# A change to a kernel

A Trainium2 kernel in raw Bass. Each change is traced through the code before it is run; then its result is given, and at the end why.

## The inputs

From the reference program:

~~~python
kernel_name = 'mk_gnn_ffn_d4_gnn_r32_3b1894'
~~~

The reference program's inputs, by name, type and shape:

~~~text
x: float32 [256, 768]
src: int32 [8192]
dst: int32 [8192]
edge_type_34: int32 [8192]
L0_gnn_W1: float32 [768, 6144]
L0_gnn_a_src1: float32 [8, 768]
L0_gnn_a_dst1: float32 [8, 768]
L0_gnn_b1: float32 [6144]
L0_gnn_W2: float32 [6144, 768]
L0_gnn_a_src2: float32 [1, 768]
L0_gnn_a_dst2: float32 [1, 768]
L0_gnn_b2: float32 [768]
L0_ffn_fc1_w: float32 [96, 768]
L0_ffn_fc1_b: float32 [96]
L0_ffn_fc2_w: float32 [768, 96]
L0_ffn_fc2_b: float32 [768]
L0_ffn_gate_pair: float32 [6, 2, 768]
L0_ffn_atom_in_w: float32 [5, 96, 768]
L0_ffn_atom_in_b: float32 [5, 96]
L0_ffn_atom_out_w: float32 [5, 768, 96]
L0_ffn_atom_out_b: float32 [5, 768]
L0_ffn_balance_bias: float32 [6, 2]
L1_gnn_W1: float32 [768, 6144]
L1_gnn_a_src1: float32 [8, 768]
L1_gnn_a_dst1: float32 [8, 768]
L1_gnn_b1: float32 [6144]
L1_gnn_W2: float32 [6144, 768]
L1_gnn_a_src2: float32 [1, 768]
L1_gnn_a_dst2: float32 [1, 768]
L1_gnn_b2: float32 [768]
L1_ffn_W1: float32 [512, 768]
L1_ffn_b1: float32 [512]
L1_ffn_W2: float32 [768, 512]
L1_ffn_b2: float32 [768]
L1_ffn_Wo: float32 [768, 768]
L1_ffn_bo: float32 [768]
L1_ffn_gamma: float32 [768]
L1_ffn_beta: float32 [768]
L2_gnn_W: float32 [768, 768]
L2_gnn_b: float32 [768]
L2_ffn_router_w: float32 [768, 8]
L2_ffn_router_b: float32 [8]
L2_ffn_w1: float32 [8, 768, 64]
L2_ffn_w2: float32 [8, 768, 64]
L2_ffn_w3: float32 [8, 64, 768]
L3_gnn_W_rel: float32 [34, 768, 768]
L3_gnn_W_root: float32 [768, 768]
L3_gnn_b_rgcn: float32 [768]
L3_gnn_W_gcn: float32 [768, 768]
L3_gnn_b_gcn: float32 [768]
L3_ffn_Wr: float32 [768, 8]
L3_ffn_br: float32 [8]
L3_ffn_W1: float32 [8, 768, 96]
L3_ffn_b1: float32 [8, 96]
L3_ffn_W2: float32 [8, 96, 768]
L3_ffn_b2: float32 [8, 768]
L3_ffn_ln_g: float32 [768]
L3_ffn_ln_b: float32 [768]
~~~

## The kernel

This version passes the check below. Parts that the changes do not touch are left out, as marked.

~~~python
from contextlib import ExitStack, contextmanager
import numpy as np
import concourse.bass as bass
from concourse import mybir
FP32 = mybir.dt.float32
BF16 = mybir.dt.bfloat16
FP32R = mybir.dt.float32r
INT32 = mybir.dt.int32
UINT32 = mybir.dt.uint32
ALU = mybir.AluOpType
ACT = mybir.ActivationFunctionType
AX = mybir.AxisListType
P = 128
N = 256
M = N // P
D = 768
K = D // P
E = 8192
ET = E // P
G = 4
RING = 3
HEADS = 8
REL = 34
HALF = D // 2
NONE = -1.0e30
LN_EPS = 1e-5
DUMP = REL * N
ROWS = DUMP + 2 * N
NCLS, ATOMS, FH = 6, 5, 96
INNER = 512
EXP2, HID2 = 8, 64
EXP3, HID3 = 8, 96
class Steps:
    def __init__(self, eng, sem):
        self.eng, self.sem, self.base, self.n = eng, sem, 0, 0
    def __call__(self, ins):
        ins.then_inc(self.sem, 1)
        self.n += 1
        self.eng.wait_ge(self.sem, self.base + self.n)
    @contextmanager
    def loop(self, first, last, each):
        before = self.n
        with self.eng.Fori(first, last) as i:
            self.base, self.n = (i - first) * each + before, 0
            yield i
            assert self.n == each, self.n
        self.base, self.n = 0, before + (last - first) * each
def gnn_ffn_kernel(nc, t):
    ctx = ExitStack()
    with ctx:
        def sb(name, shape, dt=FP32):
            return ctx.enter_context(nc.sbuf_tensor(name, shape, dt))
        def sem(name):
            return ctx.enter_context(nc.semaphore(name))
# ... lines 55 to 58 left out
        xT_hi = sb("xT_hi", [P, K, N], FP32R)
        xT_lo = sb("xT_lo", [P, K, N], FP32R)
        h_hi = sb("h_hi", [P, M, D], FP32R)
        h_lo = sb("h_lo", [P, M, D], FP32R)
        hid_hi = sb("hid_hi", [P, K, N], FP32R)
        hid_lo = sb("hid_lo", [P, K, N], FP32R)
# ... lines 65 to 93 left out
        first = sb("first", [P, G])
# ... lines 95 to 130 left out
        def batches(buf):
            return buf[:, 0:RING * G * N // 2].bitcast(BF16).rearrange("p (a g n) -> p a g n", a=RING, g=G)
        all_src, all_dst = batches(spare), batches(a_bc[:, :, :].rearrange("p a n -> p (a n)"))
        hrow = prob[0:FH + 1, 0, :]
        bank = [ctx.enter_context(nc.psum_tensor(f"bank{i}", [P, 512], FP32)) for i in range(8)]
        table = nc.dram_tensor("table", (ROWS, N), FP32, kind="Internal").ap()
# ... lines 137 to 140 left out
        w_used = sem("w_used")
# ... lines 142 to 154 left out
        ln_var, ln_std, ln_xn, ln_t, ln_high, ln_low = [sem("ln_" + s) for s in ("var", "std", "xn", "t", "high", "low")]
# ... lines 156 to 161 left out
        f_mm = [sem(f"ffn{s}_mm") for s in range(4)]
        f_act = [sem(f"ffn{s}_act") for s in range(4)]
        f_dve = [sem(f"ffn{s}_dve") for s in range(4)]
        g_mm, g_kept, g_high, g_low, g_out = [sem("gcn_" + s) for s in ("mm", "kept", "high", "low", "out")]
# ... lines 166 to 170 left out
        def nth(c):
            return c - 1 if c < C_GAT[1] else c - 3
        NTH_GAT = (0, 18)
        SHAPES = {C_FFN0: (P, (3, 3), (ATOMS + 1) * FH), C_FFN0 + 1: (FH + 1, (3, 3), D), C_FFN1: (P, (3, 3), INNER),
                  C_FFN1 + 1: (P, (3, 1), D), C_FFN2: (P, (3, 3), INNER), C_FFN2 + 1: (P, (3, 3), INNER),
                  C_FFN2 + 2: (P, (3, 1), D), C_FFN3 + 1: (HID3 + 1, (3, 3), D), C_FFN3 + 2: (HID3 + 1, (1, 1), D)}
        WHOLE = (P, (3, 3), D)
        def used(c):
            return c + 3
        NCONST = 7
        LD_MID = {1: 16 * 3, 2: 16 * 6, 3: 16 * 11}
        def row_tiles(dram, n):
            return dram.rearrange("(k p) n -> p k n", p=n)
        def flat(ap):
            return ap.rearrange("p a b -> p (a b)")
        NODE_BANKS = [[(3, 0, 512, 0), (5, 0, 256, 512)], [(6, 0, 512, 0), (7, 0, 256, 512)]]
        SUM_BANKS = [[(0, 0, 512, 0), (2, 0, 256, 512)], [(1, 0, 512, 0), (2, 256, 512, 512)]]
        HT3 = [[flat(ap[0:HID3 + 1, 2 * j:2 * j + 2, :]) for ap in (hid_hi, hid_lo)] for j in range(3)] + \
              [[ap[0:HID3 + 1, 0, 0:512] for ap in (h_hi, h_lo)]]
        ZT = [flat(ap[0:FH + 1, 2:6, :])[:, 0:ATOMS * P] for ap in (hid_hi, hid_lo)]
        REL_A = [alpha, prob]
        REL_T = [(hid_hi, hid_lo), (xT_hi, xT_lo)]
        block = ctx.enter_context(nc.Block())
        @block.sync
        def _(sp):
            sp.dma_start(x_sb[:, :, :], row_tiles(t["x"], P)).then_inc(ld_x, 16)
            for j, name in enumerate(("src", "dst", "edge_type_34")):
                sp.dma_start(edge_i[:, j, :], t[name]).then_inc(ld_edge, 16)
            def load(n, dram, shape=WHOLE):
                rows_, tiles, cols = shape
                even = rows_ - rows_ % 16
                for p in range(2):
                    part = row_tiles(dram, rows_)[:, p * tiles[0]:p * tiles[0] + tiles[p], :]
                    sp.wait_ge(w_high[p], n)
                    sp.wait_ge(w_low[p], n)
                    sp.dma_start(w_in[0:even, p, 0:tiles[p], 0:cols], part[0:even]).then_inc(w_full[p], 16)
                    if even < rows_:
                        sp.dma_start(w_in[even:rows_, p, 0:tiles[p], 0:cols], part[even:rows_]).then_inc(w_row[p], 16)
            def load_chunk(c, dram):
                load(nth(c), dram, SHAPES.get(c, WHOLE))
            def gat(layer):
                w1, w2, n0 = t[f"L{layer}_gnn_W1"], t[f"L{layer}_gnn_W2"], NTH_GAT[layer]
                load(n0 + 1, w1[:, 0:D])
                if layer == 0:
                    sp.wait_ge(zeroed, 1)
                    sp.dma_start(table.rearrange("(p t) n -> p t n", p=P),
                                 zrow[:, :].unsqueeze(1).to_broadcast([P, ROWS // P, N])).then_inc(cleared, 16)
                with sp.Fori(0, HEADS - 1) as h:
                    load(h * 2 + (n0 + 2), w1[:, bass.ds((h + 1) * D, D)])
                    load(h * 2 + (n0 + 3), w2[bass.ds(h * D, D), :])
                load(n0 + 2 * HEADS, w2[(HEADS - 1) * D:HEADS * D, :])
# ... lines 222 to 244 left out
        def _(pool):
# ... lines 246 to 249 left out
            pool.memset(hat[:, :], 1.0).then_inc(w_used, 2)
            pool.memset(first[:, :], 0.0).then_inc(b_taken, 1)
            for p in range(2):
                pool.memset(small[:, p:p + 1], 0.0).then_inc(w_high[p], 1)
# ... lines 254 to 266 left out
            def index(b):
                pool.wait_ge(e_added, b * (16 * G) + 16)
                pool.wait_ge(b_first, b + 1)
                step(pool.tensor_tensor(row_f[:, :], spill[:, bass.ds(b * G, G)], first[:, :], ALU.mult))
                step(pool.tensor_tensor(row_f[:, :], row_f[:, :], key[:, bass.ds(b * G, G)], ALU.add))
                pool.sem_inc(b_turn, 1)
                step(pool.tensor_copy(row_i[:, :], row_f[:, :]))
                pool.sem_inc(b_taken, 1)
            def add(b, g):
                pool.wait_ge(b_kept, b * 2 + (g // 2 + 1))
                pool.wait_ge(e_added, b * (16 * G) + (16 * g + 16))
                pool.sem_inc(b_turn, 1)
                pool.indirect_dma_start(
                    out=table, out_offset=bass.IndirectOffsetOnAxis(ap=row_i[:, g:g + 1], axis=0),
                    in_=rows[:, g, :], in_offset=None, compute_op=ALU.add).then_inc(e_added, 16)
            def batch(b):
                index(b)
                for g in range(G):
                    add(b, g)
            def gat(layer):
                c0, n0, b0 = C_GAT[layer], NTH_GAT[layer], layer * HEADS
                def head(h):
                    batch(h + (b0 - 1))
                with step.loop(1, HEADS - 1, 3) as h:
                    head(h)
                batch(HEADS - 2 + b0)
                batch(HEADS - 1 + b0)
# ... lines 294 to 296 left out
            pool.indirect_dma_start(
                out=table, out_offset=bass.IndirectOffsetOnAxis(ap=dump_i[:, :], axis=0),
                in_=zrow[:, :], in_offset=None, compute_op=ALU.add).then_inc(e_added, 16)
            for layer in range(2):
                gat(layer)
        @block.tensor
        def _(pe):
            def mm(out, lhsT, rhs, start=True, stop=True, **kw):
                return pe.matmul(out, lhsT, rhs, start=start, stop=stop, **kw)
            def mm3(outs, lhsT, start, stop, **kw):
                for a in range(2):
                    for out, rhs in outs:
                        for b in range(2 - a):
                            last = mm(out, lhsT[a], rhs[b], start and a + b == 0, stop and a == 1, **kw)
                return last
            def part(hi, lo, *idx):
                return hi[idx], lo[idx]
            def weights(n):
                for p in range(2):
                    pe.wait_ge(w_low[p], n + 1)
            def chunk(c):
                weights(nth(c))
            def seed(banks):
                for b in banks:
                    last = mm(bank[b][:, :], zero[:, 0:P], zero[:, :], True, False, skip_group_check=True)
                return last
            def transposed(i):
                for m in range(M):
                    pe.wait_ge(ln_xn, 2 * i + m + 1)
                    for j in range(3):
                        for k in (2 * j, 2 * j + 1):
                            last = pe.transpose(bank[3 + j][:, (k % 2) * N + m * P:(k % 2) * N + (m + 1) * P],
                                                xn[:, m, k * P:(k + 1) * P], ident[:, :])
                        if m == M - 1:
                            last.then_inc(ln_t, 1)
                pe.wait_ge(ln_low, 3 * i + 3)
            def nodes(m, banks, lhs, rhs):
                n = len(lhs)
                for k in range(n):
                    last = mm3([(bank[b][:, c0:c1], rhs(k, o, o + c1 - c0)) for (b, c0, c1, o) in banks[m]],
                               lhs[k], k == 0, k == n - 1)
                return last
            def add(m, lhs, rhs, end=False):
                n = len(lhs)
                for k in range(n):
                    last = mm3([(bank[b][:, c0:c1], rhs(k, o, o + c1 - c0)) for (b, c0, c1, o) in SUM_BANKS[m]],
                               lhs[k], False, end and k == n - 1, skip_group_check=True)
                return last
            def node_tile(hi, lo, m, ks):
                return [(hi[:, k, m * P:(m + 1) * P], lo[:, k, m * P:(m + 1) * P]) for k in range(ks)]
            def of_w(half, rows_=P):
                return lambda k, c0, c1: (w_hi[0:rows_, half, k, c0:c1], w_lo[0:rows_, half, k, c0:c1])
            def of_h(sm, c0, c1):
                return h_hi[:, sm, c0:c1], h_lo[:, sm, c0:c1]
            def batch_keys(b):
                pe.wait_ge(b_hot, b + 1)
                for g in range(G):
                    last = mm(bank[7][:, g * P:(g + 1) * P], ones[:, :], kdiag[:, g, :])
                last.then_inc(b_key, 1)
            def batch_rows(b, j, to=7):
                pe.wait_ge(b_same, b + 1)
                if j == 1 and to == 7:
                    pe.wait_ge(b_kept, b * 2 + 1)
                for g in range(2):
                    last = mm(bank[to][:, g * N:(g + 1) * N], same[:, 2 * j + g, :], osrc[:, 2 * j + g, :])
                last.then_inc(b_rows, 1)
            def spread(u):
                pe.wait_ge(scored, u + 1)
                for m in range(M):
                    last = mm(bank[7][:, m * P:(m + 1) * P], scal[:, m:m + 1].to_broadcast([P, P]), ident[:, :])
                last.then_inc(src_row, 1)
            def turn(u):
                pe.wait_ge(normed, u + 1)
                for sm in range(M):
                    for m in range(M):
                        last = pe.transpose(bank[7][:, sm * N + m * P:sm * N + (m + 1) * P], alpha[:, m, sm * P:(sm + 1) * P], ident[:, :])
                last.then_inc(aT_mm, 1)
            def parts_kept(u):
                pe.wait_ge(aT_low, u + 1)
                pe.wait_ge(h_low, u * 2 + 2)
            def gat(layer, between=lambda: None):
                c0, n0, b0 = C_GAT[layer], NTH_GAT[layer], layer * HEADS
                def up(h, n, first=False):
                    for m, banks in ((0, (5, 6)), (1, (3, 4))):
                        if not first:
                            pe.wait_ge(z_kept, (h + HEADS * layer) * 3 + (-2 if m == 0 else 0))
                        if m == 1:
                            between() if first else batch_rows(h + (b0 - 1), 0)
                        for k in range(K):
                            if m == 0 and k % 3 == 0:
                                pe.wait_ge(w_low[k // 3], n + 1)
                            last = mm3([(bank[banks[j]][:, 0:HALF], part(w_hi, w_lo, slice(0, P), 0, k, slice(j * HALF, (j + 1) * HALF)))
                                        for j in range(2)],
                                       part(xT_hi, xT_lo, slice(0, P), k, slice(m * P, (m + 1) * P)), k == 0, k == K - 1)
                        last.then_inc(*((h_mm, 1) if m == 0 else (w_used, 2 if first else 1)))
                    if not first:
                        batch_rows(h + (b0 - 1), 1)
                def down(h, n, i0, i1, last_head=False):
                    for i in range(i0, i1):
                        m, k = i // K, i % K
                        if m == 0 and k % 2 == 0:
                            pe.wait_ge(hid_low, (h + HEADS * layer) * 3 + (k // 2 + 1))
                        if m == 0 and k % 3 == 0:
                            pe.wait_ge(w_low[k // 3], n + 1)
                        last = mm3([(bank[b][:, c0_:c1], of_w(1)(k, o, o + c1 - c0_)) for (b, c0_, c1, o) in SUM_BANKS[m]],
                                   part(hid_hi, hid_lo, slice(0, P), k, slice(m * P, (m + 1) * P)), False,
                                   last_head and k == K - 1, skip_group_check=True)
                    if i1 == M * K:
                        last.then_inc(w_used, 2 if last_head else 1)
                def attend(h):
                    for j, b in enumerate((5, 3, 4)):
                        for k in (2 * j, 2 * j + 1):
                            for sm in range(M):
                                last = mm3([(bank[b][:, (k % 2) * N:(k % 2 + 1) * N], part(aT_hi, aT_lo, slice(0, P), sm))],
                                           of_h(sm, k * P, (k + 1) * P), sm == 0, sm == M - 1)
                        last.then_inc(att_mm, 1)
# ... lines 413 to 444 left out
            transposed(0)
            def count():
                def count_batch(b, a):
                    pe.wait_ge(e_hot, b + 1)
                    for g in range(G):
                        for m in range(M):
                            last = mm(bank[0][:, m * N:(m + 1) * N], all_dst[:, a, g, m * P:(m + 1) * P], all_src[:, a, g, :],
                                      False, False, skip_group_check=True)
                    last.then_inc(e_used, 1)
                with pe.Fori(0, ET // G // RING) as i:
                    for a in range(RING):
                        count_batch(i * RING + a, a)
                for a in range(ET // G % RING):
                    count_batch(ET // G // RING * RING + a, a)
                mm(bank[0][:, :], zero[:, 0:P], zero[:, :], False, True, skip_group_check=True).then_inc(e_cnt, 1)
            gat(0, count)
            transposed(1)
            chunk(C_FFN0)
            for k in range(K):
                last = mm3([(bank[3][0:FH, 0:N], part(xT_hi, xT_lo, slice(0, P), k))], of_w(0)(k, 0, FH), k == 0, k == K - 1)
            last.then_inc(f_mm[0], 1)
            for a in range(ATOMS):
                for k in range(K):
                    last = mm3([(bank[4][0:FH, a * NCLS:(a + 1) * NCLS], part(xT_hi, xT_lo, slice(0, P), k, slice(0, NCLS)))],
                               of_w(0)(k, (a + 1) * FH, (a + 2) * FH), k == 0, k == K - 1)
            last.then_inc(w_used, 1)
            pe.wait_ge(f_dve[0], 3)
            mm(bank[5][0:FH + 1, 0:2 * NCLS], ones[0:NCLS, 0:FH + 1], flat(wdiag[:, :, :])).then_inc(f_mm[0], 1)
            pe.wait_ge(f_dve[0], 7)
            chunk(C_FFN0 + 1)
            hid0 = [part(hid_hi, hid_lo, slice(0, FH + 1), 0, slice(m * P, (m + 1) * P)) for m in range(M)]
            nodes(0, NODE_BANKS, [hid0[0]] + [(ZT[0][:, d * P:(d + 1) * P], ZT[1][:, d * P:(d + 1) * P]) for d in range(ATOMS)],
                  of_w(1, FH + 1)).then_inc(f_mm[0], 1)
            nodes(1, NODE_BANKS, [hid0[1]], of_w(1, FH + 1)).then_inc(w_used, 1)
            transposed(2)
            gat(1)
            transposed(3)
            def columns(count, half, hi, lo, ks, first_bank, marks):
                for c in range(count):
                    for k in range(ks):
                        last = mm3([(bank[first_bank + c // 2][:, (c % 2) * N:(c % 2 + 1) * N], part(hi, lo, slice(0, P), k))],
                                   of_w(half)(k, c * P, (c + 1) * P), k == 0, k == ks - 1)
                    if c % 2:
                        last.then_inc(marks[c // 2], 1)
            chunk(C_FFN1)
            columns(INNER // P, 0, xT_hi, xT_lo, K, 3, (f_mm[1], w_used))
            pe.wait_ge(b_kept, 4 * HEADS)
            for sm in range(M):
                for m in range(M):
                    last = pe.transpose(bank[1][:, sm * N + m * P:sm * N + (m + 1) * P], cnt[:, 0, m, sm * P:(sm + 1) * P], ident[:, :])
            last.then_inc(e_cntT, 1)
            pe.wait_ge(f_dve[1], 2)
            chunk(C_FFN1 + 1)
            columns(K, 1, hid_hi, hid_lo, INNER // P, 5, (f_mm[1], f_mm[1], w_used))
            pe.wait_ge(f_dve[1], 5)
            chunk(C_FFN1 + 2)
            nodes(0, NODE_BANKS, node_tile(xT_hi, xT_lo, 0, K), of_w(0)).then_inc(f_mm[1], 1)
            nodes(1, NODE_BANKS, node_tile(xT_hi, xT_lo, 1, K), of_w(0)).then_inc(w_used, 1)
            def gcn(s, half, c):
                chunk(c)
                nodes(0, NODE_BANKS, node_tile(xT_hi, xT_lo, 0, K), of_w(half)).then_inc(g_mm, 1)
                nodes(1, NODE_BANKS, node_tile(xT_hi, xT_lo, 1, K), of_w(half)).then_inc(w_used, 1)
                pe.wait_ge(e_cntT_low, 1)
                pe.wait_ge(g_low, 2 * s + 2)
                for m in range(M):
                    nodes(m, NODE_BANKS, [part(cntT_hi, cntT_lo, slice(0, P), sm, slice(m * P, (m + 1) * P)) for sm in range(M)],
                          of_h).then_inc(g_out, 1)
            def router(s):
                pe.wait_ge(rw_low, s - 1)
                for m in range(M):
                    for k in range(K):
                        last = mm3([(bank[6][:, m * 8:(m + 1) * 8], part(rw_hi, rw_lo, slice(0, P), slice(k * 8, (k + 1) * 8)))],
                                   part(xT_hi, xT_lo, slice(0, P), k, slice(m * P, (m + 1) * P)), k == 0, k == K - 1)
                last.then_inc(f_mm[s], 1)
            transposed(4)
            gcn(0, 1, C_GCN2)
            transposed(5)
            router(2)
            for half, banks in ((0, (3, 4)), (1, (5, 7))):
                chunk(C_FFN2 + half)
                for m, b in enumerate(banks):
                    for k in range(K):
                        last = mm3([(bank[b][:, :], of_w(half)(k, 0, INNER))], part(xT_hi, xT_lo, slice(0, P), k, slice(m * P, (m + 1) * P)),
                                   k == 0, k == K - 1)
                last.then_inc(w_used, 1)
            pe.wait_ge(f_dve[2], 2)
            for j in range(2):
                for k in (2 * j, 2 * j + 1):
                    for m in range(M):
                        last = pe.transpose(bank[3 + j][:, (k % 2) * N + m * P:(k % 2) * N + (m + 1) * P],
                                            flat(neg_b[:, 2 * m:2 * m + 2, :])[:, k * P:(k + 1) * P], ident[:, :])
                last.then_inc(f_mm[2], 1)
            pe.wait_ge(f_dve[2], 4)
            chunk(C_FFN2 + 2)
            nodes(0, NODE_BANKS, node_tile(hid_hi, hid_lo, 0, INNER // P), of_w(0)).then_inc(f_mm[2], 1)
            nodes(1, NODE_BANKS, node_tile(hid_hi, hid_lo, 1, INNER // P), of_w(0)).then_inc(w_used, 1)
            transposed(6)
            seed((0, 1, 2))
            chunk(C_ROOT)
            add(0, node_tile(xT_hi, xT_lo, 0, K), of_w(1))
            add(1, node_tile(xT_hi, xT_lo, 1, K), of_w(1)).then_inc(w_used, 1)
            def turn_rel(r, half):
                pe.wait_ge(r_norm, r + 1)
                for sm in range(M):
                    for m in range(M):
                        last = pe.transpose(bank[7][:, sm * N + m * P:sm * N + (m + 1) * P], REL_A[half][:, m, sm * P:(sm + 1) * P], ident[:, :])
                last.then_inc(r_t, 1)
            def mean(r):
                pe.wait_ge(r_tlow, r + 1)
                for j in range(3):
                    for k in (2 * j, 2 * j + 1):
                        for sm in range(M):
                            last = mm3([(bank[3 + j][:, (k % 2) * N:(k % 2 + 1) * N], part(aT_hi, aT_lo, slice(0, P), sm))],
                                       of_h(sm, k * P, (k + 1) * P), sm == 0, sm == M - 1)
                    last.then_inc(r_mm, 1)
            def relation(r, half, ahead=True, end=False):
                if ahead:
                    turn_rel(r + 1, 1 - half)
                pe.wait_ge(r_low, r * 3 + 3)
                weights(r + nth(C_REL))
                add(0, node_tile(*REL_T[half], 0, K), of_w(half), end)
                if ahead:
                    mean(r + 1)
                add(1, node_tile(*REL_T[half], 1, K), of_w(half), end).then_inc(w_used, 1)
            turn_rel(0, 0)
            pe.wait_ge(x_low, 1)
# ... lines 571 to 580 left out
            chunk(C_FFN3)
            nodes(0, NODE_BANKS, node_tile(xT_hi, xT_lo, 0, K), of_w(1)).then_inc(f_mm[3], 1)
            pe.wait_ge(f_dve[3], 1)
            nodes(1, NODE_BANKS, node_tile(xT_hi, xT_lo, 1, K), of_w(1)).then_inc(w_used, 1)
            pe.wait_ge(f_dve[3], 3)
            for j in range(4):
                for e in (2 * j, 2 * j + 1):
                    for m in range(M):
                        last = pe.transpose(bank[3 + j][0:HID3 + 1, (e % 2) * N + m * P:(e % 2) * N + (m + 1) * P],
                                            ge[:, m, e, :], ident[:, :])
                last.then_inc(f_mm[3], 1)
            pe.wait_ge(f_dve[3], 7)
            chunk(C_FFN3 + 1)
# ... lines 594 to 599 left out
        def _(act):
# ... lines 601 to 606 left out
            act.dma_start(sbias[:, 10:16], t["L1_ffn_b2"]).then_inc(ld_const, 16)
            def row_bc(out, dram, mark):
                act.dma_start(out, dram.partition_broadcast(P)).then_inc(mark, 16)
            def load_heads(layer, h):
                for j, a in enumerate(("a_src1", "a_dst1")):
                    row_bc(a_bc[:, j, :], t[f"L{layer}_gnn_{a}"][bass.ds(h, 1), :].rearrange("a n -> (a n)"), ld_a)
            def load_last(layer):
                for j, a in enumerate(("a_src2", "a_dst2")):
                    row_bc(a_bc[:, j, :], t[f"L{layer}_gnn_{a}"][0, :], ld_a)
            def keep(out, ps, mark, func=ACT.Copy, **kw):
                act.activation(out, ps, func, **kw).then_inc(mark, 1)
            odd_rows = [0, 0]
            def high(n, free, half, shape=WHOLE):
                rows_, tiles, cols = shape
                act.wait_ge(w_used, free)
                for p in range(2):
                    act.wait_ge(w_full[p], n * 16)
                    if rows_ % 16:
                        odd_rows[p] += 16
                        act.wait_ge(w_row[p], odd_rows[p])
                    keep(w_hi[0:rows_, half, 3 * p:3 * p + tiles[p], 0:cols], w_in[0:rows_, p, 0:tiles[p], 0:cols], w_high[p])
            def high_chunk(c):
                high(nth(c), used(c - 2), c % 2, SHAPES.get(c, WHOLE))
            deviations = [0]
            def deviation(*tiles):
                for m in tiles:
                    deviations[0] += 1
                    act.wait_ge(ln_var, deviations[0])
                    keep(std[:, m:m + 1], mv[:, m, 1:2], ln_std, ACT.Sqrt, bias=LN_EPS)
            def transposed(i):
                for j in range(3):
                    act.wait_ge(ln_t, 3 * i + j + 1)
                    keep(flat(xT_hi[:, 2 * j:2 * j + 2, :]), bank[3 + j][:, :], ln_high)
            def attend(u, ahead):
                act.wait_ge(masked, u + 1)
                for m in range(M):
                    keep(prob[:, m, :], score[:, m, :], exped, ACT.Exp, bias=small[:, m:m + 1])
                ahead()
                act.wait_ge(aT_mm, u + 1)
                keep(flat(aT_hi[:, :, :]), bank[7][:, :], aT_high)
            def batch_rows(b, j, at=7):
                if j == 0:
                    act.wait_ge(e_added, b * (16 * G) + 16)
                act.wait_ge(b_rows, b * 2 + (j + 1))
                keep(flat(rows[:, 2 * j:2 * j + 2, :]), bank[at][:, :], b_kept)
            def gat(layer, after):
                c0, n0, b0 = C_GAT[layer], NTH_GAT[layer], layer * HEADS
                def head(h, ahead, first_head=False, last_head=False):
                    u = h + 9 * layer
                    for m, banks in ((0, (5, 6)), (1, (3, 4))):
                        if m == 0:
                            act.wait_ge(h_mm, h + (HEADS * layer + 1))
                        else:
                            act.wait_ge(w_used, h * 2 + used(c0))
                        for out, mark in ((h_sb, h_kept), (h_hi, h_high)):
                            for j in range(2):
                                keep(out[:, m, j * HALF:(j + 1) * HALF], bank[banks[j]][:, 0:HALF], mark)
                        if not first_head:
                            batch_rows(h + (b0 - 1), m)
                    if not last_head:
                        high(h * 2 + (n0 + 2), h * 2 + (c0 + 3), 0)
                    attend(u, ahead)
                    n2 = n0 + 2 * HEADS if last_head else h * 2 + (n0 + 3)
                    if last_head:
                        high(n2, h * 2 + (c0 + 4), 1)
                    a = (h + HEADS * layer) * 3
                    for j, b in enumerate((5, 3, 4)):
                        act.wait_ge(att_mm, a + (j + 1))
                        for k in (2 * j, 2 * j + 1):
                            last = act.activation(z_b[:, k, :], bank[b][:, (k % 2) * N:(k % 2 + 1) * N], ACT.Identity,
                                                  bias=b1_head[:, k:k + 1])
                        last.then_inc(z_kept, 1)
                    for j in range(3):
                        act.wait_ge(z_neg, a + (j + 1))
                        keep(neg_b[:, 2 * j:2 * j + 2, :], neg_b[:, 2 * j:2 * j + 2, :], z_exp, ACT.Exp)
                    if not last_head:
                        high(n2, h * 2 + (c0 + 4), 1)
                    for j in range(3):
                        act.wait_ge(elu, a + (j + 1))
                        keep(hid_hi[:, 2 * j:2 * j + 2, :], neg_b[:, 2 * j:2 * j + 2, :], hid_high)
                head(0, lambda: load_heads(layer, 1), first_head=True)
                with act.Fori(1, HEADS - 1) as h:
                    head(h, lambda: load_heads(layer, h + 1))
                head(HEADS - 1, lambda: load_last(layer), last_head=True)
                high(nth(c0 + 18), c0 + 17, 0, SHAPES.get(c0 + 18, WHOLE))
                act.wait_ge(w_used, used(c0 + 17))
                for out, mark in ((h_sb, h_kept), (h_hi, h_high)):
                    for m in range(M):
                        for (b, c0_, c1, o) in SUM_BANKS[m]:
                            keep(out[:, m, o:o + c1 - c0_], bank[b][:, c0_:c1], mark)
                attend(HEADS + 9 * layer, after)
                high_chunk(c0 + 19)
# ... lines 699 to 715 left out
            keep(gate[:, 24:26], gate[:, 22:24], f_act[0], ACT.Exp)
            act.wait_ge(f_mm[0], 1)
            keep(hrow[0:FH, :], bank[3][0:FH, 0:N], f_act[0], ACT.Gelu, bias=sbias[0:FH, 0:1])
            act.wait_ge(w_used, used(C_FFN0))
# ... lines 720 to 738 left out
            for c in range(INNER // P):
                act.wait_ge(*((f_mm[1], 1) if c < 2 else (w_used, used(C_FFN1))))
                for out in (z_b, hid_hi):
                    keep(out[:, c, :], bank[3 + c // 2][:, (c % 2) * N:(c % 2 + 1) * N], f_act[1], ACT.Relu,
# ... lines 743 to 748 left out
            for c in range(K):
                act.wait_ge(*((f_mm[1], 2 + c // 2) if c < 4 else (w_used, used(C_FFN1 + 1))))
                for out in (neg_b, xT_hi):
                    keep(out[:, c, :], bank[5 + c // 2][:, (c % 2) * N:(c % 2 + 1) * N], f_act[1], ACT.Identity,
# ... lines 753 to 756 left out
            def gcn(s, c):
                act.wait_ge(e_dinv, 1)
                for m in range(M):
                    act.wait_ge(*((g_mm, s + 1) if m == 0 else (w_used, used(c))))
                    for out, mark in ((h_sb, g_kept), (h_hi, g_high)):
                        for (b, c0, c1, o) in NODE_BANKS[m]:
                            keep(out[:, m, o:o + c1 - c0], bank[b][:, c0:c1], mark, scale=dinv[:, m:m + 1])
# ... lines 764 to 780 left out
            for j in range(2):
                act.wait_ge(f_mm[2], 2 + j)
                keep(flat(hid_hi[:, 2 * j:2 * j + 2, :]), bank[3 + j][:, :], f_act[2])
            high_chunk(C_ROOT)
            for m in range(M):
                act.wait_ge(*((f_mm[2], 4) if m == 0 else (w_used, used(C_FFN2 + 2))))
                for (b, c0, c1, o) in NODE_BANKS[m]:
                    keep(outb[:, m, o:o + c1 - c0], bank[b][:, c0:c1], f_act[2])
# ... lines 789 to 792 left out
            def load_counts(r, half):
                act.dma_start(ct[:, half, :, :], table[bass.ds(r * N, N), :].rearrange("(m p) n -> p m n", p=P))\
                   .then_inc(ld_ct[half], 16)
# ... lines 796 to 825 left out
            for j in range(4):
                act.wait_ge(f_mm[3], 3 + j)
                keep(HT3[j][0], bank[3 + j][0:HID3 + 1, :], f_act[3])
            deviation(0, 1)
        @block.vector
        def _(dve):
            step = Steps(dve, dve_step)
            add_, mul, mx = ALU.add, ALU.mult, ALU.max
            def tt(out, a, b, op):
                return dve.tensor_tensor(out, a, b, op)
            def ts(out, a, s1, op0, s2=None, op1=None):
                return dve.tensor_scalar(out, a, s1, s2, op0, op1) if op1 is not None else dve.tensor_scalar(out, a, s1, None, op0)
            def dot(out, a, b, acc, op0=mul, op1=add_):
                return dve.tensor_tensor_reduce(out=out, in0=a, in1=b, scale=1.0, scalar=0.0, op0=op0, op1=op1, accum_out=acc)
            def low_of(out, whole, high_, mark):
                tt(out, whole, high_.bitcast(FP32), ALU.subtract).then_inc(mark, 1)
            def low(n, half, shape=WHOLE):
                rows_, tiles, cols = shape
                for p in range(2):
                    dve.wait_ge(w_high[p], n + 1)
                    low_of(w_lo[0:rows_, half, 3 * p:3 * p + tiles[p], 0:cols], w_in[0:rows_, p, 0:tiles[p], 0:cols],
                           w_hi[0:rows_, half, 3 * p:3 * p + tiles[p], 0:cols], w_low[p])
            def low_chunk(c):
                low(nth(c), c % 2, SHAPES.get(c, WHOLE))
            moments_taken = [0]
            def moments(buf, m):
                for j in range(2):
                    last = dve.bn_stats(stats[:, m, j, :], buf[:, m, j * HALF:(j + 1) * HALF])
                step(last)
                dve.bn_aggr(mv[:, m, :], flat(stats[:, m, :, :])).then_inc(ln_var, 1)
                moments_taken[0] += 1
                dve.wait_ge(ln_std, moments_taken[0])
                step(dve.reciprocal(rstd[:, m:m + 1], std[:, m:m + 1]))
            def normalise(m):
                moments(x_sb, m)
                ts(xn[:, m, :], x_sb[:, m, :], mv[:, m, 0:1], ALU.subtract, rstd[:, m:m + 1], mul).then_inc(ln_xn, 1)
            def transposed(i):
                for j in range(3):
                    dve.wait_ge(ln_high, 3 * i + j + 1)
                    low_of(flat(xT_lo[:, 2 * j:2 * j + 2, :]), bank[3 + j][:, :], flat(xT_hi[:, 2 * j:2 * j + 2, :]), ln_low)
            def turned(i, bias=None):
                dve.wait_ge(ln_xn, 2 * i + 2)
                transposed(i)
                if bias is not None:
                    dve.wait_ge(ld_bias, 16 * (bias + 1))
                    for m in range(M):
                        last = tt(x_sb[:, m, :], x_sb[:, m, :], bias_bc[:, :], add_)
                    step(last)
            def scores(u, layer, ahead, together=False):
                dve.wait_ge(ld_a, u * 32 + 32)
                def h_parts(m):
                    dve.wait_ge(h_high, u * 4 + (2 * m + 2))
                    low_of(h_lo[:, m, :], h_sb[:, m, :], h_hi[:, m, :], h_low)
# ... lines 879 to 911 left out
            def batch_firsts(b):
                dve.wait_ge(b_key, b + 1)
                for g in range(G):
                    last = dve.tensor_scalar(same[:, g, :], bank[7][:, g * P:(g + 1) * P], key[:, bass.ds(b * G + g, 1)], None, ALU.is_equal)
                last.then_inc(b_same, 1)
                dve.wait_ge(b_same, b + 1)
                tt(kdiag[:, :, :], same[:, :, :], tril[:, :].unsqueeze(1).to_broadcast([P, G, P]), mul).then_inc(b_tri, 1)
                dve.wait_ge(b_tri, b + 1)
                dve.wait_ge(b_taken, b + 1)
                dve.tensor_reduce(first[:, :], kdiag[:, :, :], AX.X, mx).then_inc(b_first, 1)
            def gat(layer):
                c0, n0 = C_GAT[layer], NTH_GAT[layer]
                step(ts(flat(mask[:, :, :]), flat(cnt[:, layer, :, :]), 0.0, ALU.is_equal, NONE, mul))
                def head(h, first_head=False, last_head=False):
                    b = h + HEADS * layer
                    step(dve.tensor_copy(b1_head[:, :], b1c[:, layer, bass.ds(h * K, K)]))
                    scores(h + 9 * layer, layer, lambda: None if first_head or last_head else low(h * 2 + (n0 + 2), 0))
                    if first_head:
                        low(n0 + 2, 0)
                    for g in range(G):
                        dve.tensor_scalar(osrc[:, g, :], iota[:, :], edge_f[:, 0, bass.ds(b * G + g, 1)], None, ALU.is_equal)
                        last = dve.tensor_scalar(kdiag[:, g, :], ident[:, :], key[:, bass.ds(b * G + g, 1)], None, mul)
                    last.then_inc(b_hot, 1)
                    if last_head:
                        low(n0 + 2 * HEADS, 1)
                    a = (h + HEADS * layer) * 3
                    for j in range(3):
                        dve.wait_ge(z_kept, a + (j + 1))
                        ts(flat(neg_b[:, 2 * j:2 * j + 2, :]), flat(z_b[:, 2 * j:2 * j + 2, :]), 0.0, ALU.min).then_inc(z_neg, 1)
                    for j in range(3):
                        dve.wait_ge(z_exp, a + (j + 1))
                        dve.scalar_tensor_tensor(flat(neg_b[:, 2 * j:2 * j + 2, :]), flat(neg_b[:, 2 * j:2 * j + 2, :]), -1.0,
                                                 flat(z_b[:, 2 * j:2 * j + 2, :]), add_, mx).then_inc(elu, 1)
                    if not last_head:
                        batch_firsts(b)
                    for j in range(3):
                        dve.wait_ge(hid_high, a + (j + 1))
                        low_of(hid_lo[:, 2 * j:2 * j + 2, :], neg_b[:, 2 * j:2 * j + 2, :], hid_hi[:, 2 * j:2 * j + 2, :], hid_low)
                    if last_head:
                        batch_firsts(b)
                    else:
                        low(h * 2 + (n0 + 3), 1)
                head(0, first_head=True)
                with step.loop(1, HEADS - 1, 9 + layer) as h:
                    head(h)
                head(HEADS - 1, last_head=True)
                low_chunk(c0 + 18)
                scores(HEADS + 9 * layer, layer, lambda: None, together=True)
                low_chunk(c0 + 19)
                for m in range(M):
                    dve.wait_ge(att2_mm, 2 * layer + m + 1)
                    step(to_stream(m))
                    normalise(m)
            def to_stream(m):
                for (b, c0, c1, o) in NODE_BANKS[m]:
                    last = tt(x_sb[:, m, o:o + c1 - c0], x_sb[:, m, o:o + c1 - c0], bank[b][:, c0:c1], add_)
                return last
# ... lines 969 to 978 left out
            def one_hot(b, a):
                dve.wait_ge(e_used, b + 1)
                for g in range(G):
                    for j, out in ((0, all_src), (1, all_dst)):
                        last = dve.tensor_scalar(out[:, a, g, :], iota[:, :], edge_f[:, j, bass.ds(b * G + g, 1)], None, ALU.is_equal)
                last.then_inc(e_hot, 1)
# ... lines 985 to 1033 left out
            low_of(hid_lo[0:FH + 1, 0, :], hrow, hid_hi[0:FH + 1, 0, :], f_dve[0])
            dve.wait_ge(f_mm[0], 2)
            for d, n0, dn, s0, ds_, cnt_, r in [(3, 0, 2, 0, 1, 3, 0), (4, 1, 2, 0, 1, 3, 0)] + \
                    [(l, 2 * l, 1, 3, 1, 2, 1) for l in range(3)]:
# ... lines 1038 to 1043 left out
            low(NTH_GAT[1] + 1, 0)
            dve.wait_ge(f_mm[0], 3)
            step(to_stream(0))
            normalise(0)
# ... lines 1048 to 1052 left out
            def plus_beta():
                for m in range(M):
                    last = tt(x_sb[:, m, :], x_sb[:, m, :], beta_bc[:, :], add_)
                step(last)
            def affine_out(m, bias):
                for (b, c0, c1, o) in NODE_BANKS[m]:
                    if bias:
                        last = tt(h_sb[:, m, o:o + c1 - c0], bank[b][:, c0:c1], hbias_bc[:, o:o + c1 - c0], add_)
                    else:
                        last = dve.tensor_copy(h_sb[:, m, o:o + c1 - c0], bank[b][:, c0:c1])
                step(last)
                moments(h_sb, m)
                step(dve.scalar_tensor_tensor(h_sb[:, m, :], h_sb[:, m, :], mv[:, m, 0:1], gamma_bc[:, :], ALU.subtract, mul))
                return dve.scalar_tensor_tensor(x_sb[:, m, :], h_sb[:, m, :], rstd[:, m:m + 1], x_sb[:, m, :], mul, add_)
# ... lines 1067 to 1082 left out
            for m in range(M):
                dve.wait_ge(*((f_mm[1], 4) if m == 0 else (w_used, used(C_FFN1 + 2))))
                step(affine_out(m, True))
                normalise(m)
            def gcn_low(s):
                for m in range(M):
                    dve.wait_ge(g_kept, 4 * s + 2 * m + 2)
                    dve.wait_ge(g_high, 4 * s + 2 * m + 2)
                    low_of(h_lo[:, m, :], h_sb[:, m, :], h_hi[:, m, :], g_low)
                dve.wait_ge(rw_high, s + 1)
                low_of(rw_lo[:, :], rw[:, :], rw_hi[:, :], rw_low)
            def gcn_out(s):
                for m in range(M):
                    dve.wait_ge(g_out, 2 * s + m + 1)
                    for (b, c0, c1, o) in NODE_BANKS[m]:
                        xs = x_sb[:, m, o:o + c1 - c0]
                        last = dve.scalar_tensor_tensor(xs, bank[b][:, c0:c1], dinv[:, m:m + 1], xs, mul, add_)
                    step(last)
                    normalise(m)
# ... lines 1102 to 1107 left out
            def bc(ap):
                return ap.to_broadcast([P, M, 8])
            i8 = iota8[:, :].unsqueeze(1).to_broadcast([P, M, 8])
            def first_max(p, o):
                step(dve.tensor_reduce(lg[:, o, :, 0], lg[:, p, :, :], AX.X, mx))
                step(tt(lg[:, o + 1, :, :], lg[:, p, :, :], bc(lg[:, o, :, 0:1]), ALU.is_equal))
                step(tt(lg[:, o + 1, :, :], lg[:, o + 1, :, :], i8, mul))
                step(dve.tensor_reduce(lg[:, o + 2, :, 0], lg[:, o + 1, :, :], AX.X, ALU.min))
                step(tt(lg[:, o + 3, :, :], i8, bc(lg[:, o + 2, :, 0:1]), ALU.is_equal))
            def route(s):
                dve.wait_ge(f_mm[s], 1)
                step(tt(lg[:, 0, :, :], bank[6][:, 0:M * 8].rearrange("p (m e) -> p m e", m=M),
                        rb[:, :].unsqueeze(1).to_broadcast([P, M, 8]), add_))
                step(dve.tensor_reduce(lg[:, 15, :, 0], lg[:, 0, :, :], AX.X, mx))
                tt(lg[:, 1, :, :], lg[:, 0, :, :], bc(lg[:, 15, :, 0:1]), ALU.subtract).then_inc(f_dve[s], 1)
                dve.wait_ge(f_act[s], 1)
                step(dve.tensor_reduce(lg[:, 15, :, 1], lg[:, 2, :, :], AX.X, add_))
                step(dve.reciprocal(lg[:, 15, :, 2], lg[:, 15, :, 1]))
                step(tt(lg[:, 3, :, :], lg[:, 2, :, :], bc(lg[:, 15, :, 2:3]), mul))
# ... lines 1127 to 1150 left out
            def shares(half, landed):
                dve.wait_ge(ld_ct[half], landed)
                step(dve.tensor_reduce(small[:, 0:M], ct[:, half, :, :], AX.X, add_))
                step(ts(small[:, 2:4], small[:, 0:M], 1.0, mx))
                step(dve.reciprocal(small[:, 4:6], small[:, 2:4]))
                for m in range(M):
                    last = ts(REL_A[half][:, m, :], ct[:, half, m, :], small[:, 4 + m:5 + m], mul)
                last.then_inc(r_norm, 1)
# ... lines 1159 to 1192 left out
            for m in range(M):
                dve.wait_ge(*((f_mm[3], 2) if m == 0 else (w_used, used(C_FFN3))))
                for (b, c0, c1, o) in NODE_BANKS[m]:
                    last = tt(h_sb[:, m, o:o + c1 - c0], bank[b][:, c0:c1], hbias_bc[:, o:o + c1 - c0], add_)
# ... lines 1197 to 1208 left out
            for m in range(M):
                dve.wait_ge(w_used, used(C_FFN3 + 1 + m))
                affine_out(m, False).then_inc(out_ready, 1)
                dve.wait_ge(out_ready, m + 1)
def kernel(**inputs):
# ... lines 1214 to 1217 left out
    def put(name, v):
        arrays[name] = np.ascontiguousarray(v)
# ... lines 1220 to 1248 left out
    for name, v in arrays.items():
        t[name] = nc.dram_tensor(name, v.shape, mybir.dt.from_np(v.dtype), kind="ExternalInput").ap()
    t["out"] = nc.dram_tensor("out", (N, D), FP32, kind="ExternalOutput").ap()
# ... lines 1252 to 1255 left out
~~~

## The check

Each version is built for the chip and then run in the instruction-level simulator with its race detector on. The run must end, and the outputs must be finite and agree with the reference within bounds. A version can fail by a data race, a semaphore race, a deadlock, NaN or inf, wrong values, a read of memory that it has not written, or a refusal by the build. The simulator fills memory that was never written with NaN and refuses most reads of bytes that still belong to an earlier tile.

## Change 1, to the kernel above

~~~diff
--- before.py
+++ after.py
@@ -329,16 +329,22 @@
                                                 xn[:, m, k * P:(k + 1) * P], ident[:, :])
                         if m == M - 1:
                             last.then_inc(ln_t, 1)
-                pe.wait_ge(ln_low, 3 * i + 3)
-            def nodes(m, banks, lhs, rhs):
+            def pair(mark, before, k):
+                if k % 2 == 0:
+                    pe.wait_ge(mark, before + k // 2 + 1)
+            def nodes(m, banks, lhs, rhs, mark=None, before=0):
                 n = len(lhs)
                 for k in range(n):
+                    if mark is not None:
+                        pair(mark, before, k)
                     last = mm3([(bank[b][:, c0:c1], rhs(k, o, o + c1 - c0)) for (b, c0, c1, o) in banks[m]],
                                lhs[k], k == 0, k == n - 1)
                 return last
-            def add(m, lhs, rhs, end=False):
+            def add(m, lhs, rhs, end=False, mark=None, before=0):
                 n = len(lhs)
                 for k in range(n):
+                    if mark is not None:
+                        pair(mark, before, k)
                     last = mm3([(bank[b][:, c0:c1], rhs(k, o, o + c1 - c0)) for (b, c0, c1, o) in SUM_BANKS[m]],
                                lhs[k], False, end and k == n - 1, skip_group_check=True)
                 return last
@@ -385,6 +391,8 @@
                         for k in range(K):
                             if m == 0 and k % 3 == 0:
                                 pe.wait_ge(w_low[k // 3], n + 1)
+                            if m == 0 and first:
+                                pair(ln_low, 6 * layer, k)
                             last = mm3([(bank[banks[j]][:, 0:HALF], part(w_hi, w_lo, slice(0, P), 0, k, slice(j * HALF, (j + 1) * HALF)))
                                         for j in range(2)],
                                        part(xT_hi, xT_lo, slice(0, P), k, slice(m * P, (m + 1) * P)), k == 0, k == K - 1)
@@ -461,6 +469,7 @@
             transposed(1)
             chunk(C_FFN0)
             for k in range(K):
+                pair(ln_low, 3, k)
                 last = mm3([(bank[3][0:FH, 0:N], part(xT_hi, xT_lo, slice(0, P), k))], of_w(0)(k, 0, FH), k == 0, k == K - 1)
             last.then_inc(f_mm[0], 1)
             for a in range(ATOMS):
@@ -479,30 +488,30 @@
             transposed(2)
             gat(1)
             transposed(3)
-            def columns(count, half, hi, lo, ks, first_bank, marks):
+            def columns(count, half, hi, lo, ks, first_bank, marks, mark, before):
                 for c in range(count):
                     for k in range(ks):
+                        if c == 0:
+                            pair(mark, before, k)
                         last = mm3([(bank[first_bank + c // 2][:, (c % 2) * N:(c % 2 + 1) * N], part(hi, lo, slice(0, P), k))],
                                    of_w(half)(k, c * P, (c + 1) * P), k == 0, k == ks - 1)
                     if c % 2:
                         last.then_inc(marks[c // 2], 1)
             chunk(C_FFN1)
-            columns(INNER // P, 0, xT_hi, xT_lo, K, 3, (f_mm[1], w_used))
+            columns(INNER // P, 0, xT_hi, xT_lo, K, 3, (f_mm[1], w_used), ln_low, 9)
             pe.wait_ge(b_kept, 4 * HEADS)
             for sm in range(M):
                 for m in range(M):
                     last = pe.transpose(bank[1][:, sm * N + m * P:sm * N + (m + 1) * P], cnt[:, 0, m, sm * P:(sm + 1) * P], ident[:, :])
             last.then_inc(e_cntT, 1)
-            pe.wait_ge(f_dve[1], 2)
             chunk(C_FFN1 + 1)
-            columns(K, 1, hid_hi, hid_lo, INNER // P, 5, (f_mm[1], f_mm[1], w_used))
-            pe.wait_ge(f_dve[1], 5)
+            columns(K, 1, hid_hi, hid_lo, INNER // P, 5, (f_mm[1], f_mm[1], w_used), f_dve[1], 0)
             chunk(C_FFN1 + 2)
-            nodes(0, NODE_BANKS, node_tile(xT_hi, xT_lo, 0, K), of_w(0)).then_inc(f_mm[1], 1)
+            nodes(0, NODE_BANKS, node_tile(xT_hi, xT_lo, 0, K), of_w(0), f_dve[1], 2).then_inc(f_mm[1], 1)
             nodes(1, NODE_BANKS, node_tile(xT_hi, xT_lo, 1, K), of_w(0)).then_inc(w_used, 1)
             def gcn(s, half, c):
                 chunk(c)
-                nodes(0, NODE_BANKS, node_tile(xT_hi, xT_lo, 0, K), of_w(half)).then_inc(g_mm, 1)
+                nodes(0, NODE_BANKS, node_tile(xT_hi, xT_lo, 0, K), of_w(half), ln_low, 12 + 9 * s).then_inc(g_mm, 1)
                 nodes(1, NODE_BANKS, node_tile(xT_hi, xT_lo, 1, K), of_w(half)).then_inc(w_used, 1)
                 pe.wait_ge(e_cntT_low, 1)
                 pe.wait_ge(g_low, 2 * s + 2)
@@ -513,6 +522,8 @@
                 pe.wait_ge(rw_low, s - 1)
                 for m in range(M):
                     for k in range(K):
+                        if m == 0:
+                            pair(ln_low, 15 + 9 * (s - 2), k)
                         last = mm3([(bank[6][:, m * 8:(m + 1) * 8], part(rw_hi, rw_lo, slice(0, P), slice(k * 8, (k + 1) * 8)))],
                                    part(xT_hi, xT_lo, slice(0, P), k, slice(m * P, (m + 1) * P)), k == 0, k == K - 1)
                 last.then_inc(f_mm[s], 1)
@@ -534,14 +545,13 @@
                         last = pe.transpose(bank[3 + j][:, (k % 2) * N + m * P:(k % 2) * N + (m + 1) * P],
                                             flat(neg_b[:, 2 * m:2 * m + 2, :])[:, k * P:(k + 1) * P], ident[:, :])
                 last.then_inc(f_mm[2], 1)
-            pe.wait_ge(f_dve[2], 4)
             chunk(C_FFN2 + 2)
-            nodes(0, NODE_BANKS, node_tile(hid_hi, hid_lo, 0, INNER // P), of_w(0)).then_inc(f_mm[2], 1)
+            nodes(0, NODE_BANKS, node_tile(hid_hi, hid_lo, 0, INNER // P), of_w(0), f_dve[2], 2).then_inc(f_mm[2], 1)
             nodes(1, NODE_BANKS, node_tile(hid_hi, hid_lo, 1, INNER // P), of_w(0)).then_inc(w_used, 1)
             transposed(6)
             seed((0, 1, 2))
             chunk(C_ROOT)
-            add(0, node_tile(xT_hi, xT_lo, 0, K), of_w(1))
+            add(0, node_tile(xT_hi, xT_lo, 0, K), of_w(1), mark=ln_low, before=18)
             add(1, node_tile(xT_hi, xT_lo, 1, K), of_w(1)).then_inc(w_used, 1)
             def turn_rel(r, half):
                 pe.wait_ge(r_norm, r + 1)
~~~

### Trace

1. The hunks, in order.
 - (a) `transposed(i)` loses `pe.wait_ge(ln_low, 3 * i + 3)`. `pair` is added, and `nodes` and `add` take `mark` and `before`.
 - (b) `up` waits by pair on `ln_low` from 6 * layer, for m == 0 and `first`. It writes banks 5 and 6.
 - (c) FFN0's first product waits from 3 and writes bank 3.
 - (d) `columns` takes a mark: FFN1 from `ln_low` 9 (banks 3, 4), then from `f_dve[1]` 0 (banks 5, 6, 7). The third FFN1 product uses `f_dve[1]` from 2.
 - (e) `gcn` waits from 12 + 9 * s and writes banks 3 and 5 first.
 - (f) `router` waits from 15 + 9 * (s - 2) and writes bank 6.
 - (g) FFN2's last product waits on `f_dve[2]` from 2. The root `add` waits on `ln_low` from 18.

2. Counts. The vector engine's `transposed(i)` increments `ln_low` three times, after values 3i+1, 3i+2 and 3i+3. `pair` acts at k = 0, 2, 4 and waits for before+1, before+2, before+3. The bases are 0 and 6 for i = 0 and 2; 3 for i = 1; 9 for i = 3; 12 for i = 4; 15 for i = 5; 18 for i = 6. With s = 1 the gcn base is 21 (i = 7) and router(3) has 24 (i = 8). Every base matches, and no target exceeds the old one. Tiles k = 2j and 2j+1 of `xT_hi`/`xT_lo` are covered by the j-th increment, so the SBUF operands are ready when read.

3. What else did the removed wait protect? Transposed tiles for j = 0, 1, 2 sit in banks 3, 4, 5. ScalarE reads each with `keep(flat(xT_hi[...]), bank[3 + j][:, :], ln_high)`, and VectorE reads each with `low_of(..., bank[3 + j][:, :], ..., ln_low)`. The old wait for 3i+3 therefore released all three banks. The new first wait, 3i+1, releases only bank 3. So each consumer's first destination bank needs checking.

4. FFN0, FFN1 and router. FFN0 writes `bank[3]` after `ln_low` >= 4, when bank 3's readers are done. Bank 4 follows only after the k = 4 wait for 6. `columns` at first_bank 3 keeps c = 0 and 1 in bank 3. Its c = 0 pass reaches the wait for 12 before c = 2 touches bank 4. Router writes bank 6, which holds no transposed tile. Its m == 0 pass waits for all three increments before the next products write banks 3, 4, 5 and 7. These are ordered.

5. FFN1's second and third products, and FFN2's last.
 - `columns(K, 1, hid...)` writes bank 5 upward, and the removed count 2 is reached at its k = 2, since INNER // P is 4.
 - The third product waits `f_dve[1]` >= 3, 4, 5 and writes banks 3 and 5 first. Bank 5 held columns 0 and 1, whose ScalarE reads feed the first of those increments by pair. The vector lines producing it are left out, but the pair meaning matches the old totals 2 and 5.
 - FFN2's last product waits 3 then 4 and writes banks 3 and 5. Bank 3 is the j = 0 tile and bank 4 is not a destination, so the early start does not touch the j = 1 source.
 - The root product uses banks 0 to 2, and its seed likewise, away from banks 3 to 5.

6. `up` with `first`. Its m == 0 banks are `(5, 6)`, and `mm3` loops over both outputs inside k. At k = 0 in layer 1 the sequence is: `w_low[0]` wait, `pair(ln_low, 6, 0)`, meaning `ln_low` >= 7, then a matmul with start into `bank[5][:, 0:HALF]`. Value 7 says that VectorE finished bank 3 only. Bank 5 still holds the transposed k = 4 and 5 tiles. Its ScalarE copy (ln_high 9) and VectorE subtract (ln_low 9) need not have begun.

7. Does the weight wait order it instead? In layer 1, VectorE issues `low(NTH_GAT[1] + 1, 0)` before `to_stream(0)` and `normalise(0)`, which precede the layer's transposes. Thus that weight part increments `w_low` before the transposes exist, and its wait does not cover bank 5's readers. `z_kept` waits are skipped under `if not first`. The callers of `up` fall in left-out lines of `gat`, so an intervening seed or wait cannot be read there. No printed line closes the gap.

8. Can TensorE's own order help? The transposes into bank 5 precede the matmul on the same engine, and matmuls complete in program order, so the write pair is ordered. The readers are on other engines and need semaphores. The Trainium skill's PSUM page says engines must be guarded by bank and quadrant, and that two engines on one bank at once is a collision. The matmul at k = 0 covers 128 partitions and columns 0 to 383 of bank 5, which are exactly bytes that ScalarE and VectorE still have to read. Only the k = 4 wait, for 9, would release them, and it comes four steps after the write.

9. `gcn` repeats the pattern. After `transposed(4)`, `nodes(0, NODE_BANKS, ..., ln_low, 12 + 9 * s)` writes `(3, 0, 512, 0)` and `(5, 0, 256, 512)` at k = 0 under `ln_low` >= 13. Bank 5 is free only at 15. Whether `chunk(C_GCN2)`'s low part comes after the transposes on VectorE lies in left-out lines, so this is secondary support.

10. Deadlock or uninitialised reads? All new targets are at most the old ones, and the late reads of bank 5 depend only on `ln_t` and `ln_high`, which the premature matmul does not block. The run proceeds and the conflicting accesses coexist. Finite damage to `xT` tiles 4 and 5 would be a later consequence.

11. Weighing. Operand readiness is correct everywhere, but the removed wait also released PSUM bank 5, and `up` writes that bank after only the first third has been consumed. The conflict is unordered whatever the timing, and the race detector should meet it before any value comparison. The forecast is a data race on bank 5 between TensorE's matmul and the ScalarE/VectorE evacuation.

Verdict before the run: it fails with a data race (chance of passing: 4 in 100).

### Result

The version failed with a data race.

~~~text
PsumBankConflict: PSUM bank conflict (core 0): PE WRITE(bank5) and the earlier Activation READ(bank5) both use PSUM bank 5, partitions 0-31, and nothing orders them: the earlier instruction is Activation instruction #303 and engine PE is only synchronized with Activation instructions through #301.
Prior Instruction I-3680 : ACT Activation wait:S[ln_t]>=9 out=[dt.float32r@xT_hi_set+1024:[[1536, 128], [1, 512]]] in=[dt.float32@bank5_set:[[512, 128], [1, 512]], 0, 1, 0] func=ActivationFunctionType.Copy  update:S[ln_high]++1
Current Instruction I-1367 :  PE Matmult wait:S[ln_low]>=7 out=[dt.float32@bank5_set:[[512, 128], [1, 384]]] in=[dt.float32r@w_hi_set:[[9216, 128], [1, 384]], dt.float32r@xT_hi_set:[[1536, 128], [1, 128]]] start_tensor_calc=True stop_tensor_calc=False tile_size=(128, 128) tile_position=(0, 0) 
~~~

## Trying a fix

Step 6 found this: the PE write is `up`'s 384-column start into `bank5` under `ln_low` >= 7, and the earlier read is ScalarE's copy, itself waiting for `ln_t` >= 9. Step 9's `gcn` has the same slip. Each must fill its free bank first and bank 5 afterwards.

~~~diff
--- before.py
+++ after.py
@@ -389,12 +389,13 @@
                         if m == 1:
                             between() if first else batch_rows(h + (b0 - 1), 0)
-                        for k in range(K):
-                            if m == 0 and k % 3 == 0:
-                                pe.wait_ge(w_low[k // 3], n + 1)
-                            if m == 0 and first:
-                                pair(ln_low, 6 * layer, k)
-                            last = mm3([(bank[banks[j]][:, 0:HALF], part(w_hi, w_lo, slice(0, P), 0, k, slice(j * HALF, (j + 1) * HALF)))
-                                        for j in range(2)],
-                                       part(xT_hi, xT_lo, slice(0, P), k, slice(m * P, (m + 1) * P)), k == 0, k == K - 1)
+                        for js in (((1,), (0,)) if m == 0 and first else ((0, 1),)):
+                            for k in range(K):
+                                if m == 0 and k % 3 == 0:
+                                    pe.wait_ge(w_low[k // 3], n + 1)
+                                if m == 0 and first:
+                                    pair(ln_low, 6 * layer, k)
+                                last = mm3([(bank[banks[j]][:, 0:HALF], part(w_hi, w_lo, slice(0, P), 0, k, slice(j * HALF, (j + 1) * HALF)))
+                                            for j in js],
+                                           part(xT_hi, xT_lo, slice(0, P), k, slice(m * P, (m + 1) * P)), k == 0, k == K - 1)
                         last.then_inc(*((h_mm, 1) if m == 0 else (w_used, 2 if first else 1)))
                     if not first:
@@ -512,5 +513,6 @@
             def gcn(s, half, c):
                 chunk(c)
-                nodes(0, NODE_BANKS, node_tile(xT_hi, xT_lo, 0, K), of_w(half), ln_low, 12 + 9 * s).then_inc(g_mm, 1)
+                nodes(0, [NODE_BANKS[0][:1]], node_tile(xT_hi, xT_lo, 0, K), of_w(half), ln_low, 12 + 9 * s)
+                nodes(0, [NODE_BANKS[0][1:]], node_tile(xT_hi, xT_lo, 0, K), of_w(half)).then_inc(g_mm, 1)
                 nodes(1, NODE_BANKS, node_tile(xT_hi, xT_lo, 1, K), of_w(half)).then_inc(w_used, 1)
                 pe.wait_ge(e_cntT_low, 1)
~~~

The bank 6 pass of `up` and the bank 3 pass of `gcn` each reach the third `ln_low` count before bank 5 is written, so both of its readers are finished. Sums per bank keep their order, and the final matmul still carries `h_mm` or `g_mm`. Repeated waits are already met. The remaining risk is an earlier reader of bank 6, or a left-out reader behind the `f_dve` pair counts, that the old full waits covered; both look ordered. Chance of passing: 86 in 100.

The patched version passed the check.

The run confirms that, with bank 6 filled first, the `up` called with `first` in layer 1 no longer conflicts on bank 5. It does not prove the `gcn` hunk alone, whose need rests partly on left-out lines, and the patched version was not run on a chip. The patch cures the fault and keeps the waits by pair, giving up only bank 5's early start. "Each must fill its free bank first" is too strong: waiting for the third `ln_low` count before k = 0 would also order the write.

## Why change 1 failed

The deciding rule is in the Trainium skill's PSUM page: accesses by two engines to one bank and quadrant need ordering, whatever the operands in SBUF. Before the change, `pe.wait_ge(ln_low, 3 * i + 3)` gave it, for it also released the banks that held the transposed tiles. A chip is exposed to harm too: the page records `PSUM_COLLISION` and wrong reads, and the copy could also read overwritten data.

The trace in hindsight. The forecast was right. Step 6 decided it, with step 7 removing the weight wait as cover and step 8 ruling out TensorE's own order; these hold.

Step 7 left open an unseen wait in the callers of `up`; the message settles that none orders this pair. Step 5 rested partly on left-out vector lines, and the passing run reported nothing against its reading. Step 9 left the `gcn` order open. The failing run did not settle it; in the patched version `nodes` fills bank 3 first, and its waits reach the third count before bank 5 is written.

To carry over. When one wait for a whole set of tiles is split into waits per pair, check which PSUM banks the old wait also freed, and compare the banks that the consumer writes before each later wait with the tiles not yet drained.
